# S4 state-space convolution followed by a gated recurrence with layer norms

A Trainium2 kernel in Tile, and a series of changes to it. Each change is traced through the code, then its result is given.

A setup phase discretises the state matrix, squares it seven times into `aps`, scales the vectors into `bm16` and stores the first 128 kernel taps behind 128 rows of zeros in the DRAM tile `kpad`. The main loop then handles 16 groups of 32 channels: TensorE convolves fp16 high/low pairs with `t0` and `m` through `mm3`, carries chunk states with `chain_in` and `chain_step`, and ScalarE applies Gelu before the rows go to `y_d`. While one group is convolved, the taps and normalised inputs of later groups and the gate weights are prepared in slots that rotate by tag. The last part reads `y_d` back, normalises it, adds the residual, and runs a gated recurrence over eight steps `t` before storing `out`. The framework tracks every read and write, places the semaphores, and passes a slot on when all accesses of its earlier tile are done.

## The inputs

The reference program's inputs, by name, type and shape:

~~~text
L0_attn_r: float32 [8, 2048, 512]
L0_attn_B_re: float32 [64]
L0_attn_B_im: float32 [64]
L0_attn_C_re: float32 [512, 64]
L0_attn_C_im: float32 [512, 64]
L0_attn_P_re: float32 [64]
L0_attn_P_im: float32 [64]
L0_attn_Q_re: float32 [64]
L0_attn_Q_im: float32 [64]
L0_attn_diag_re: float32 [64]
L0_attn_diag_im: float32 [64]
L0_attn_step: float32 [1]
L0_attn_D: float32 [1]
L0_ffn_wf: float32 [512, 512]
L0_ffn_uf: float32 [512, 512]
L0_ffn_bf: float32 [512]
L0_ffn_wi: float32 [512, 512]
L0_ffn_ui: float32 [512, 512]
L0_ffn_bi: float32 [512]
L0_ffn_wc: float32 [512, 512]
L0_ffn_uc: float32 [512, 512]
L0_ffn_bc: float32 [512]
L0_ffn_wo: float32 [512, 512]
L0_ffn_uo: float32 [512, 512]
L0_ffn_bo: float32 [512]
L0_ffn_in_c: float32 [512]
~~~

## The kernel

This version passes the check below.

~~~python
import math
from contextlib import ExitStack
import numpy as np
import concourse.bass as bass
import concourse.tile as tile
from concourse import mybir
from concourse._compat import with_exitstack
F16 = mybir.dt.float16
F32 = mybir.dt.float32
I32 = mybir.dt.int32
AF = mybir.ActivationFunctionType
ALU = mybir.AluOpType
AX = mybir.AxisListType
PSUM = bass.MemoryType.PSUM
DRAM = bass.MemoryType.DRAM
P = 128
L = 2048
H = 512
NB = 8
NS = 64
NJ = L // P
G = 32
NG = H // G
GB = G * NB
HS = 16
EPS = 1e-5
SC = 32.0
SW = 64.0
LEV = 7
TCKW = dict(schedule_with_timeline_sim=True)
KT = H // P
WS = (1, 4, 6, 8, 10, 11, 13, 14)
JF = 2
ND1 = 3
ND = (2, 2, 3, 3, 3, 3) + (5,) * 10
QRE, QIM, B1, B2, P1, P2, LRE, LIM, STEP, DD = range(10)
@with_exitstack
def s4_gated_block(ctx, tc, a, dbg=None):
    nc = tc.nc
    V, S, T, Q = nc.vector, nc.scalar, nc.tensor, nc.gpsimd
    dma = nc.sync.dma_start
    const = ctx.enter_context(tc.tile_pool(name="const", bufs=1))
    dram = ctx.enter_context(tc.tile_pool(name="dram", bufs=1, space=DRAM))
    kpad = dram.tile([2, H // HS, 2 * P, HS], F16, name="kpad")
    y_d = dram.tile([NJ, P, H // HS, NB, HS], F32, name="y_d")
    x1_d = dram.tile([NJ, P, NB, H], F32, name="x1_d")
    cst = const.tile([P, 2 * P + 3 * NJ + 2], F32, name="cst")
    dma(out=cst, in_=a["consts"])
    ident = cst[:, 0:P]
    jmat = cst[:, P : 2 * P]
    ccos = cst[:, 2 * P : 2 * P + NJ]
    csin = cst[:, 2 * P + NJ : 2 * P + 2 * NJ]
    cnco = cst[:, 2 * P + 2 * NJ : 2 * P + 3 * NJ]
    sg = cst[:, 2 * P + 3 * NJ : 2 * P + 3 * NJ + 1]
    nsg = cst[:, 2 * P + 3 * NJ + 1 : 2 * P + 3 * NJ + 2]
    kctx = ExitStack()
    kp = kctx.enter_context(tc.tile_pool(name="kp", bufs=1))
    pcol = kp.tile([P, 10], F32, name="pcol")
    dma(out=pcol, in_=a["pcol"])
    def col(i):
        return pcol[:, i : i + 1]
    at16 = kp.tile([P, 2, P], F16, name="at16")
    bm16 = kp.tile([P, 2, P], F16, name="bm16")
    aps = kp.tile([P, LEV + 1, 2, P], F16, name="aps")
    ch16 = kp.tile([P, 2, H], F16, name="ch16")
    unsc = const.tile([P, 1], F32, name="unsc")
    def split(hi, lo, src):
        S.activation(hi, src, AF.Copy)
        V.tensor_tensor(lo, src, hi, ALU.subtract)
    nhalf = const.tile([P, NB], F32, name="nhalf")
    V.memset(nhalf, -0.5)
    mu1 = kp.tile([P, NJ, NB], F32, name="mu1")
    rs1 = kp.tile([P, NJ, NB], F32, name="rs1")
    cb = kctx.enter_context(tc.tile_pool(name="cb", bufs=2))
    ectx, mctx, rctx, pctx = ExitStack(), ExitStack(), ExitStack(), ExitStack()
    ce = ectx.enter_context(tc.tile_pool(name="ce", bufs=1))
    cm = mctx.enter_context(tc.tile_pool(name="cm", bufs=1))
    cr = rctx.enter_context(tc.tile_pool(name="cr", bufs=2))
    xp = pctx.enter_context(tc.tile_pool(name="xs", bufs=2, side="right"))
    pm_ = kctx.enter_context(tc.tile_pool(name="pm", bufs=2, space=PSUM))
    with ExitStack() as sctx:
        sp = sctx.enter_context(tc.tile_pool(name="setup", bufs=1, side="right"))
        ps = sctx.enter_context(tc.tile_pool(name="setup_ps", bufs=2, space=PSUM))
        lamb = sp.tile([P, 2 * NS], F32, name="lamb")
        dma(out=lamb, in_=a["lamb"])
        prow = sp.tile([2, 3, 2, NS], F32, name="prow")
        dma(out=prow, in_=a["prow"])
        sg2 = sp.tile([2, 2], F32, name="sg2")
        dma(out=sg2, in_=a["sg2"])
        NQ = NJ
        dri = cb.tile([P, 2, NQ, NS], F32, name="dri", tag="m", bufs=4)
        ck = cb.tile([P, 3, H], F32, name="ck", tag="t0", bufs=3)
        craw, cs, kk = ck[:, 0], ck[:, 1], ck[:, 2]
        khz = cb.tile([P, 3, H], F16, name="khz", tag="t0", bufs=3)
        kh, zz = khz[:, 0:2], khz[0 : H // HS, 2]
        nc.scalar.dma_start(out=craw, in_=a["ct"])
        V.memset(zz, 0.0)
        for hl in range(2):
            nc.scalar.dma_start(out=kpad[hl, :, 0:P].rearrange("g (i t) h -> g i (t h)", i=4), in_=zz[:, None, :].to_broadcast([H // HS, 4, H]))
        stc = sp.tile([P, 1], F32, name="stc")
        V.tensor_scalar(stc, col(STEP), 1e-6, None, ALU.max)
        hs = sp.tile([P, 1], F32, name="hs")
        V.tensor_scalar(hs, stc, 0.5, None, ALU.mult)
        rhs_ = sp.tile([P, 1], F32, name="rhs_")
        V.reciprocal(rhs_, hs)
        lre = lamb[:, None, 0:NS].to_broadcast([P, NQ, NS])
        lim = lamb[:, None, NS:].to_broadcast([P, NQ, NS])
        nco = cnco[:, :, None].to_broadcast([P, NQ, NS])
        sth = sp.tile([P, NQ], F32, name="sth")
        V.tensor_scalar(sth, csin, rhs_, None, ALU.mult)
        dre, dim = dri[:, 0], dri[:, 1]
        V.tensor_tensor(dim, nco, lim, ALU.mult)
        Q.tensor_tensor(dre, nco, lre, ALU.mult)
        V.tensor_tensor(dim, dim, sth[:, :, None].to_broadcast([P, NQ, NS]), ALU.add)
        dss = cb.tile([P, 2, NQ, NS], F32, name="dss", tag="m", bufs=4)
        dsq, dsr = dss[:, 0], dss[:, 1]
        S.activation(dsq, dim, AF.Square)
        S.activation(dsr, dre, AF.Square)
        V.tensor_tensor(dsq, dsq, dsr, ALU.add)
        V.reciprocal(dsq, dsq)
        dcat = cb.tile([P, NQ, 2, NS], F32, name="dcat", tag="m", bufs=4)
        Q.tensor_tensor(dcat[:, :, 0, :], dre, dsq, ALU.mult)
        V.tensor_tensor(dcat[:, :, 1, :], dim, dsq, ALU.mult)
        wc = sp.tile([P, 4], F32, name="wc")
        tw = sp.tile([P, 1], F32, name="tw")
        sb2 = sp.tile([P, 1], F32, name="sb2")
        for i, (x1, x2) in enumerate(((B1, B2), (P1, P2))):
            V.tensor_scalar(sb2, col(x2), col(QIM), sg, ALU.mult, ALU.mult)
            V.scalar_tensor_tensor(wc[:, 2 * i : 2 * i + 1], col(x1), col(QRE), sb2, ALU.mult, ALU.add)
            V.tensor_scalar(tw, col(x2), col(QRE), nsg, ALU.mult, ALU.mult)
            V.scalar_tensor_tensor(wc[:, 2 * i + 1 : 2 * i + 2], col(x1), col(QIM), tw, ALU.mult, ALU.add)
        dT = cb.tile([P, NQ, P], F32, name="dT", tag="m", bufs=4)
        for q in range(0, NQ, 4):
            ptr = ps.tile([P, 4, P], F32, name="ptr")
            for i in range(4):
                T.transpose(ptr[:, i, :], dcat[:, q + i].rearrange("p c n -> p (c n)"), ident)
            (S.copy if q % 8 else V.tensor_copy)(dT[:, q : q + 4, :], ptr)
        pk = ps.tile([P, NQ, 4], F32, name="pk", tag="ptr")
        for q in range(NQ):
            T.matmul(pk[:, q, :], lhsT=dT[:, q, :], rhs=wc, start=True, stop=True)
        def cinv(out, z, n, tag):
            w = z.shape[-1]
            sq = sp.tile([n, 2, w], F32, name="sq" + tag)
            V.tensor_tensor(sq, z, z, ALU.mult)
            den = sp.tile([n, w], F32, name="den" + tag)
            V.tensor_tensor(den, sq[:, 0, :], sq[:, 1, :], ALU.add)
            V.reciprocal(den, den)
            V.tensor_tensor(out[:, 0, :], z[:, 0, :], den, ALU.mult)
            V.scalar_tensor_tensor(out[:, 1, :], z[:, 1, :], -1.0, den, ALU.mult, ALU.mult)
        def cmul(out, x, y, n, tag):
            w = x.shape[-1]
            t1 = sp.tile([n, 2, w], F32, name="t1" + tag, tag=f"t1_{n}_{w}")
            t2 = sp.tile([n, 2, w], F32, name="t2" + tag, tag=f"t2_{n}_{w}")
            V.tensor_tensor(t1, x, y, ALU.mult)
            V.tensor_tensor(out[:, 0, :], t1[:, 0, :], t1[:, 1, :], ALU.subtract)
            V.tensor_tensor(t2[:, 0, :], x[:, 0, :], y[:, 1, :], ALU.mult)
            V.tensor_tensor(t2[:, 1, :], x[:, 1, :], y[:, 0, :], ALU.mult)
            V.tensor_tensor(out[:, 1, :], t2[:, 0, :], t2[:, 1, :], ALU.add)
        kc = sp.tile([P, NQ, 4], F32, name="kc")
        V.tensor_tensor(kc, pk, ccos[:, :, None].to_broadcast([P, NQ, 4]), ALU.mult)
        kd = sp.tile([P, 2, NQ], F32, name="kd")
        V.tensor_scalar(kd[:, 0, :], kc[:, :, 2], 1.0, None, ALU.add)
        V.tensor_copy(kd[:, 1, :], kc[:, :, 3])
        kn = sp.tile([P, 2, NQ], F32, name="kn")
        V.tensor_copy(kn, kc[:, :, 0:2].rearrange("p q c -> p c q"))
        ki = sp.tile([P, 2, NQ], F32, name="ki")
        cinv(ki, kd, P, "h")
        kap = sp.tile([P, 2, NQ], F32, name="kap")
        cmul(kap, kn, ki, P, "i")
        e2i = sp.tile([P, 2, NQ], F32, name="e2i")
        V.tensor_copy(e2i, cst[:, 2 * P : 2 * P + 2 * NJ].rearrange("p (c q) -> p c q", c=2))
        ek = sp.tile([P, 2, NQ], F32, name="ek")
        cmul(ek, kap, e2i, P, "j")
        r8 = sp.tile([P, NQ, 8], F32, name="r8")
        V.tensor_copy(r8[:, :, 0:2].rearrange("p q c -> p c q"), e2i)
        V.tensor_copy(r8[:, :, 2:4].rearrange("p q c -> p c q"), ek)
        V.tensor_copy(r8[:, :, 4], csin)
        V.tensor_copy(r8[:, :, 5], cnco)
        V.tensor_copy(r8[:, :, 6], ek[:, 1, :])
        V.tensor_scalar(r8[:, :, 7], ek[:, 0, :], -1.0, None, ALU.mult)
        psum_s = ps.tile([8, 2 * NS], F32, name="psum_s", tag="ptr")
        for q in range(NQ):
            T.matmul(psum_s, lhsT=r8[:, q, :], rhs=dcat[:, q].rearrange("p c n -> p (c n)"), start=(q == 0), stop=(q == NQ - 1))
        s8 = sp.tile([8, 2, 2, NS], F32, name="s8")
        V.tensor_copy(s8, psum_s.rearrange("p (c n) -> p c n", c=2)[:, :, None, :].to_broadcast([8, 2, 2, NS]))
        psw = ps.tile([P, P], F32, name="pt")
        for c in range(2):
            T.matmul(psw[:, 0:4], lhsT=s8[:, c].rearrange("p d n -> p (d n)"), rhs=ident[0:8, 4 * c : 4 * c + 4], start=(c == 0), stop=(c == 1))
        cf = sp.tile([P, 4], F32, name="cf")
        V.tensor_scalar(cf[:, 0:1], col(B1), 1.0 / L, None, ALU.mult)
        V.tensor_scalar(cf[:, 1:2], col(B2), sg, 1.0 / L, ALU.mult, ALU.mult)
        V.tensor_scalar(cf[:, 2:3], col(P1), -1.0 / L, None, ALU.mult)
        V.tensor_scalar(cf[:, 3:4], col(P2), nsg, 1.0 / L, ALU.mult, ALU.mult)
        wprod = sp.tile([P, 4], F32, name="wprod")
        V.tensor_tensor(wprod, psw[:, 0:4], cf, ALU.mult)
        sq16 = cb.tile([P, 16, P], F32, name="sq16", tag="t0", bufs=3)
        vv = sq16[:, LEV + 1]
        V.tensor_reduce(vv[:, 0:1], wprod, AX.X, ALU.add)
        pq = sp.tile([2, 2, 2, NS], F32, name="pq")
        V.tensor_scalar(pq[:, 0, 0, :], prow[:, 0, 0, :], sg2[:, 0:1], None, ALU.mult)
        V.tensor_scalar(pq[:, 1, 1, :], prow[:, 1, 1, :], sg2[:, 0:1], None, ALU.mult)
        V.tensor_copy(pq[:, 0, 1, :], prow[:, 0, 1, :])
        V.tensor_copy(pq[:, 1, 0, :], prow[:, 1, 0, :])
        one_m = sp.tile([2, 2, NS], F32, name="one_m")
        hneg = sp.tile([P, 1], F32, name="hneg")
        V.tensor_scalar(hneg, hs, -1.0, None, ALU.mult)
        V.tensor_scalar(one_m[:, 0, :], prow[:, 2, 0, :], hneg[0:2], 1.0, ALU.mult, ALU.add)
        V.tensor_scalar(one_m[:, 1, :], prow[:, 2, 1, :], hneg[0:2], None, ALU.mult)
        dgr = sp.tile([2, 2, NS], F32, name="dgr")
        cinv(dgr, one_m, 2, "a")
        dgp = sp.tile([2, 2, NS], F32, name="dgp")
        cmul(dgp, dgr, pq[:, 0], 2, "b")
        bv = sp.tile([2, 2, NS], F32, name="bv")
        cmul(bv, dgr, pq[:, 1], 2, "c")
        qdp = sp.tile([2, 2, NS], F32, name="qdp")
        cmul(qdp, dgp, pq[:, 1], 2, "d")
        ssum = sp.tile([2, 2, 1], F32, name="ssum")
        V.tensor_reduce(ssum, qdp, AX.X, ALU.add)
        s1 = sp.tile([2, 2, 1], F32, name="s1")
        V.tensor_scalar(s1[:, 0, :], ssum[:, 0, :], hs[0:2], 1.0, ALU.mult, ALU.add)
        V.tensor_scalar(s1[:, 1, :], ssum[:, 1, :], hs[0:2], None, ALU.mult)
        s1i = sp.tile([2, 2, 1], F32, name="s1i")
        cinv(s1i, s1, 2, "e")
        V.tensor_scalar(s1i, s1i, stc[0:2], -1.0, ALU.mult, ALU.mult)
        av = sp.tile([2, 2, NS], F32, name="av")
        tav = sp.tile([2, 2, NS], F32, name="tav")
        V.tensor_scalar(tav[:, 0, :], dgp[:, 1, :], s1i[:, 1, :], None, ALU.mult)
        V.tensor_scalar(tav[:, 1, :], dgp[:, 0, :], s1i[:, 1, :], None, ALU.mult)
        V.scalar_tensor_tensor(av[:, 0, :], dgp[:, 0, :], s1i[:, 0, :], tav[:, 0, :], ALU.mult, ALU.subtract)
        V.scalar_tensor_tensor(av[:, 1, :], dgp[:, 1, :], s1i[:, 0, :], tav[:, 1, :], ALU.mult, ALU.add)
        V.tensor_scalar(bv[:, 1, :], bv[:, 1, :], -1.0, None, ALU.mult)
        omc = sp.tile([P, 2, 1], F32, name="omc")
        V.tensor_scalar(omc[:, 0, :], col(LRE), hneg, 1.0, ALU.mult, ALU.add)
        V.tensor_scalar(omc[:, 1, :], col(LIM), hneg, None, ALU.mult)
        dgc = sp.tile([P, 2, 1], F32, name="dgc")
        cinv(dgc, omc, P, "f")
        lc = sp.tile([P, 2, 1], F32, name="lc")
        V.tensor_scalar(lc[:, 0, :], col(LRE), stc, None, ALU.mult)
        V.tensor_scalar(lc[:, 1, :], col(LIM), stc, None, ALU.mult)
        dge = sp.tile([P, 2, 1], F32, name="dge")
        cmul(dge, dgc, lc, P, "g")
        ndge = sp.tile([P, 1], F32, name="ndge")
        V.tensor_scalar(ndge, dge[:, 1, :], -1.0, None, ALU.mult)
        def et(name):
            return sp.tile([P, P], F32, name=name, bufs=2)
        e, etr, atr = et("e"), et("etr"), sq16[:, 0]
        atrs = [atr]
        pe = ps.tile([P, P], F32, name="pe")
        T.matmul(pe, lhsT=av.rearrange("p c n -> p (c n)"), rhs=bv.rearrange("p c n -> p (c n)"), start=True, stop=True)
        pt = ps.tile([P, P], F32, name="pt")
        T.matmul(pt, lhsT=bv.rearrange("p c n -> p (c n)"), rhs=av.rearrange("p c n -> p (c n)"), start=True, stop=True)
        V.scalar_tensor_tensor(e, ident, dge[:, 0, :], pe, ALU.mult, ALU.add)
        V.scalar_tensor_tensor(e, jmat, dge[:, 1, :], e, ALU.mult, ALU.add)
        V.scalar_tensor_tensor(etr, ident, dge[:, 0, :], pt, ALU.mult, ALU.add)
        V.scalar_tensor_tensor(etr, jmat, ndge, etr, ALU.mult, ALU.add)
        V.tensor_tensor(atr, etr, ident, ALU.add)
        def keep_a(lv, e):
            af = et("af")
            Q.tensor_tensor(af, e, ident, ALU.add)
            split(aps[:, lv, 0, :], aps[:, lv, 1, :], af)
        def double_v(lv, atr):
            n = 1 << lv
            pv = ps.tile([P, P], F32, name="pe")
            T.matmul(pv[:, 0:n], lhsT=atr, rhs=vv[:, 0:n], start=True, stop=True)
            V.tensor_copy(vv[:, n : 2 * n], pv[:, 0:n])
        keep_a(0, e)
        for lv in range(1, LEV + 1):
            pe = ps.tile([P, P], F32, name="pe")
            T.matmul(pe, lhsT=atr, rhs=e, start=True, stop=True)
            pt = ps.tile([P, P], F32, name="pt")
            T.matmul(pt, lhsT=e, rhs=atr, start=True, stop=True)
            e2, etr2, atr2 = et("e"), et("etr"), sq16[:, lv]
            V.tensor_tensor(e2, pe, e, ALU.add)
            V.tensor_tensor(etr2, pt, etr, ALU.add)
            V.tensor_tensor(atr2, etr2, ident, ALU.add)
            e, etr, atr = e2, etr2, atr2
            double_v(lv - 1, atrs[-1])
            atrs.append(atr)
            keep_a(lv, e)
        split(at16[:, 0, :], at16[:, 1, :], atr)
        mx = sp.tile([P, 2], F32, name="mx")
        V.tensor_reduce(mx[:, 0:1], vv, AX.X, ALU.max, apply_absolute_value=True)
        V.tensor_scalar(mx[:, 1:2], col(DD), -1.0, None, ALU.mult)
        V.tensor_tensor(mx[:, 1:2], mx[:, 1:2], col(DD), ALU.max)
        V.tensor_scalar(mx[:, 1:2], mx[:, 1:2], SC / 16384.0, None, ALU.mult)
        mxx = sp.tile([P, 1], F32, name="mxx")
        V.tensor_tensor(mxx, mx[:, 0:1], mx[:, 1:2], ALU.max)
        V.tensor_scalar(mxx, mxx, 1e-30, None, ALU.max)
        pm = ps.tile([P, P], F32, name="pt")
        T.transpose(pm[0:1, :], mxx, ident)
        mrow = sp.tile([1, P], F32, name="mrow")
        V.tensor_reduce(mrow[:, 0:1], pm[0:1, :], AX.X, ALU.max)
        orow = sp.tile([1, P], F32, name="orow")
        V.memset(orow, 1.0)
        pm2 = ps.tile([P, P], F32, name="pe")
        T.matmul(pm2[:, 0:1], lhsT=orow, rhs=mrow[:, 0:1], start=True, stop=True)
        mall = sp.tile([P, 1], F32, name="mall")
        V.tensor_copy(mall, pm2[:, 0:1])
        V.tensor_scalar(mall.bitcast(I32), mall.bitcast(I32), 0x7F800000, None, ALU.bitwise_and)
        svi = sp.tile([P, 1], I32, name="svi")
        V.tensor_scalar(svi, mall.bitcast(I32), -1.0, float(253 << 23), ALU.mult, ALU.add)
        sv = svi.bitcast(F32)
        V.tensor_scalar(unsc, mall, 2.0 / SC, None, ALU.mult)
        vs = sq16[:, LEV + 2]
        V.tensor_scalar(vs, vv, sv, None, ALU.mult)
        pb = ps.tile([P, P], F32, name="pt")
        T.transpose(pb, vs, ident)
        split(bm16[:, 0, :], bm16[:, 1, :], pb)
        V.tensor_scalar(cs, craw, nsg, SC, ALU.mult, ALU.mult)
        split(ch16[:, 0, :], ch16[:, 1, :], cs)
        pkk = ps.tile([P, H], F32, name="ptr")
        T.matmul(pkk, lhsT=vs, rhs=cs, start=True, stop=True)
        V.tensor_copy(kk, pkk)
        dsc = sp.tile([P, 1], F32, name="dsc")
        V.tensor_scalar(dsc, col(DD), sv, SC, ALU.mult, ALU.mult)
        V.tensor_scalar(kk[0:1, :], kk[0:1, :], dsc[0:1], None, ALU.add)
        split(kh[:, 0, :], kh[:, 1, :], kk)
        for hl in range(2):
            dma(out=kpad[hl, :, P : 2 * P].rearrange("g t h -> t g h"), in_=kh[:, hl, :].rearrange("p (g h) -> p g h", h=HS))
    WORDER = (0, 1, 2, 4, 5, 6, 3, 7)
    wts, wls, wpool = {}, {}, {}
    def open_weights(n, bufs):
        wpool[n] = ctx.enter_context(tc.tile_pool(name=f"fw{n}", bufs=bufs, side="right", reuse_waits="tile"))
    def weight_load(w, k, n):
        wls[w, k] = wpool[n].tile([P, 2, H], F32, name="wl")
        d = dma(out=wls[w, k], in_=a["wt"][w, k : k + 2].rearrange("k p m -> p k m"))
        if w in WORDER[6:]:
            tc.keep_in_program_order(d)
    def weight_split(w, k, n):
        if w not in wts:
            i = WORDER.index(w)
            wts[w] = wpool[0 if i < 2 else 1 if i < 6 else 3].tile([P, 2, KT, H], F16, name=f"w{w}", bufs=1)
        hi, lo, wl = wts[w][:, 0, k : k + 2], wts[w][:, 1, k : k + 2], wls.pop((w, k))
        S.activation(hi, wl, AF.Copy, scale=SW)
        V.scalar_tensor_tensor(lo, wl, SW, hi, ALU.mult, ALU.subtract)
    def mm3(out, w, x, start=True, stop=True):
        T.matmul(out, lhsT=w(0), rhs=x(0), start=start, stop=False)
        T.matmul(out, lhsT=w(1), rhs=x(0), start=False, stop=False)
        T.matmul(out, lhsT=w(0), rhs=x(1), start=False, stop=stop)
    yrow = {}
    def yload(q, cj, tp, sl=slice(0, H // HS)):
        if (q, cj, tp) not in yrow:
            yrow[q, cj, tp] = FE.tile([P, H // HS, 2, HS], F32, name=f"y{cj}", bufs=1)
        dma(out=yrow[q, cj, tp][:, sl], in_=y_d[2 * q + cj, :, sl, 2 * tp : 2 * tp + 2])
    JQ = 8
    JP = 2
    MAN = {mybir.EngineType.PE, mybir.EngineType.Activation, mybir.EngineType.DVE, mybir.EngineType.Pool}
    with ExitStack() as cctx:
        px = cctx.enter_context(tc.tile_pool(name="px", bufs=3, space=PSUM, reuse_waits="tile"))
        py = cctx.enter_context(tc.tile_pool(name="py", bufs=3, space=PSUM, reuse_waits="tile"))
        us, xs_, ms, t0s, xgs, pxs, pys, ys = ({} for _ in range(8))
        def stats(j):
            HB, nd = NB // 2, ND[j]
            mv = xp.tile([P, NB, 2], F32, name="mv")
            sm = xp.tile([P, 3, NB], F32, name="sm")
            ve = xp.tile([P, NB], F32, name="ve")
            st = xp.tile([P, NB, 6], F32, name="st")
            xh = []
            for i in range(2):
                tag = ("y", "xg", "y", "xg", "u2")[(2 * j + i) % 5]
                xh.append((cr if tag == "xg" else ce if tag == "u2" else cb).tile([P, NG, HB, G], F32, name="xs", tag=tag, bufs=1 if tag == "u2" else 2))
                dma(out=xh[i], in_=a["xr"][j, :, :, i * HB : (i + 1) * HB])
            row = lambda b: xh[b // HB][:, :, b % HB, :]
            for b in range(nd):
                V.bn_stats(st[:, b, :], row(b))
                V.bn_aggr(mv[:, b, :], st[:, b, :])
            na = NB - nd
            for b in range(na):
                jk = xp.tile([P, NG, G], F16, name="jk", bufs=1)
                S.activation(jk, row(nd + b), AF.Copy, accum_out=sm[:, 0, b : b + 1])
            S.mul(sm[:, 1, 0:na], sm[:, 0, 0:na], -1.0 / H)
            for b in range(na):
                jk = xp.tile([P, NG, G], F16, name="jk", bufs=1)
                S.activation(jk, row(nd + b), AF.Square, bias=sm[:, 1, b : b + 1], accum_out=sm[:, 2, b : b + 1])
            Q.tensor_scalar(ve[:, 0:nd], mv[:, 0:nd, 1], EPS, None, ALU.add)
            Q.tensor_scalar(ve[:, nd:], sm[:, 2, 0:na], 1.0 / H, EPS, ALU.mult, ALU.add)
            Q.tensor_tensor(rs1[:, j, :], ve, nhalf, ALU.pow)
            Q.tensor_copy(mu1[:, j, 0:nd], mv[:, 0:nd, 0])
            Q.tensor_scalar(mu1[:, j, nd:], sm[:, 1, 0:na], -1.0, None, ALU.mult)
            xc = xp.tile([P, 2, NB, G], F32, name="xc")
            for i in range(2):
                bs = slice(i * HB, (i + 1) * HB)
                Q.tensor_tensor(xc[:, :, bs], xh[i][:, 0:2], mu1[:, None, j, bs, None].to_broadcast([P, 2, HB, G]), ALU.subtract)
            V.tensor_tensor(xc, xc, rs1[:, None, j, :, None].to_broadcast([P, 2, NB, G]), ALU.mult)
            for g in range(2):
                xv = xc[:, g].rearrange("p b h -> p h b")
                S.activation(us[g][:, j, 0], xv, AF.Copy)
                Q.tensor_tensor(us[g][:, j, 1], xv, us[g][:, j, 0], ALU.subtract)
        def load_x(g):
            us[g] = (cb, cr, ce)[g % 3].tile([P, NJ, 2, G, NB], F16, name="u", tag=f"u{g % 3}", bufs=1)
            for jq in range(NJ // JQ):
                xg = cr.tile([P, JQ, NB, G], F32, name="xg")
                dma(out=xg, in_=a["xr"][jq * JQ : (jq + 1) * JQ, :, g].rearrange("j p b h -> p j b h"))
                xgs[g, jq] = xg
        def norm_x(g, jp, part):
            if g not in us or not 0 <= jp < NJ // JP:
                return
            j0 = jp * JP
            js = slice(j0, j0 + JP)
            u, xg = us[g], xgs[g, j0 // JQ][:, j0 % JQ : j0 % JQ + JP]
            x3, xv = xg.rearrange("p j b h -> p (j b) h"), xg.rearrange("p j b h -> p j h b")
            bc = lambda m: m[:, js, :].rearrange("p j b -> p (j b)")[:, :, None].to_broadcast([P, JP * NB, G])
            if part == 0:
                Q.tensor_tensor(x3, x3, bc(mu1), ALU.subtract)
            elif part == 1:
                V.tensor_tensor(x3, x3, bc(rs1), ALU.mult)
            elif part == 2:
                S.activation(u[:, js, 0], xv, AF.Copy)
            else:
                (V if g == 2 else Q).tensor_tensor(u[:, js, 1], xv, u[:, js, 0], ALU.subtract)
        def chain_in(g, j):
            if j == 0:
                xs_[g] = (ce, cb)[g % 2].tile([P, NJ - 1, 2, GB], F16, name="x", bufs=1)
            u = us[g].rearrange("p j i h b -> p j i (h b)")
            pxs[g, j] = px.tile([P, GB], F32, name="pxt")
            mm3(pxs[g, j], lambda i: bm16[:, i, :], lambda i: u[:, j, i, :], stop=(j == 0))
        def chain_step(g, j):
            x, pxt = xs_[g], pxs.pop((g, j))
            if j:
                mm3(pxt, lambda i: at16[:, i, :], lambda i: x[:, j - 1, i, :], start=False)
            split(x[:, j, 0, :], x[:, j, 1, :], pxt)
        def load_taps(g):
            for sl in (2 * g, 2 * g + 1):
                t0 = cb.tile([P, 2, P, HS], F16, name="t0", bufs=3)
                base = kpad[:, sl, 1 : P + 1, :]
                tap = bass.AP(base.tensor, base.offset, [[HS, P], [2 * P * H, 2], [1, P * HS]])
                dma(out=t0.rearrange("p i t h -> p i (t h)"), in_=tap)
                t0s[sl] = t0
                m = cb.tile([P, 2, P, HS], F16, name="m", bufs=4)
                Q.tensor_copy(m[:, :, 0:4, :], mb[:, :, :, sl * HS : (sl + 1) * HS])
                ms[sl] = m
        def tap_step(sl, lv, k):
            m, n = ms[sl], 1 << lv
            kw = min(n, 512 // HS)
            pmt = pm_.tile([P, 512], F32, name="pmt")
            pv = pmt[:, 0 : kw * HS]
            mm3(pv, lambda i: aps[:, lv, i, :], lambda i: m[:, i, k : k + kw, :].rearrange("p k h -> p (k h)"))
            split(m[:, 0, n + k : n + k + kw, :].rearrange("p k h -> p (k h)"),
                  m[:, 1, n + k : n + k + kw, :].rearrange("p k h -> p (k h)"), pv)
        def tap_steps(g):
            steps = [(lv, k) for lv in range(2, LEV) for k in range(0, 1 << lv, min(1 << lv, 512 // HS))]
            return [(sl, lv, k) for lv, k in steps for sl in (2 * g, 2 * g + 1)]
        def conv_mm(g, c):
            u, x = us[g], xs_[g]
            if c % 2 == 0:
                pys[g] = py.tile([P, 4, NJ * NB], F32, name="pyt")
            for hg in (2 * c, 2 * c + 1):
                sl, hm = 2 * g + hg // HS, hg % HS
                t0, m = t0s[sl], ms[sl]
                o = pys[g][:, hg % 4, :]
                mm3(o, lambda i: t0[:, i, :, hm], lambda i: u[:, :, i, hg, :], stop=False)
                mm3(o[:, NB:], lambda i: m[:, i, :, hm], lambda i: x[:, :, i, hg * NB : (hg + 1) * NB], start=False)
        def conv_out(g, c4):
            h4 = c4 * 4 % HS
            if h4 == 0:
                ys[g] = cb.tile([P, NJ * NB, HS], F32, name="y")
            y = ys[g]
            S.activation(y[:, :, h4 : h4 + 4].rearrange("p c h -> p h c"), pys[g], AF.Gelu, scale=unsc)
            if h4 == HS - 4:
                sl = (g * G + c4 * 4) // HS
                dma(out=y_d[:, :, sl].rearrange("j p b h -> p j (b h)"), in_=y.rearrange("p (j b) h -> p j (b h)", b=NB))
        def conv_last(g):
            u, x = us[g], xs_[g]
            yt = {}
            for j0, j1, hn in ((0, JF, HS), (JF, NJ, 4)):
                n = j1 - j0
                for sl in (2 * g, 2 * g + 1):
                    t0, m = t0s[sl], ms[sl]
                    if j0 == 0:
                        yt[sl] = cb.tile([P, NJ * NB, HS], F32, name="y")
                    y = yt[sl][:, j0 * NB : j1 * NB]
                    for h0 in range(0, HS, hn):
                        pyt = py.tile([P, hn, n * NB], F32, name="pyt")
                        for hm in range(h0, h0 + hn):
                            hg = sl % 2 * HS + hm
                            o, c = pyt[:, hm - h0], NB if j0 == 0 else 0
                            mm3(o, lambda i: t0[:, i, :, hm], lambda i: u[:, j0:j1, i, hg, :], stop=False)
                            mm3(o[:, c:], lambda i: m[:, i, :, hm],
                                lambda i: x[:, max(j0 - 1, 0) : j1 - 1, i, hg * NB : (hg + 1) * NB], start=False)
                        S.activation(y[:, :, h0 : h0 + hn].rearrange("p c h -> p h c"), pyt, AF.Gelu, scale=unsc)
                    d = dma(out=y_d[j0:j1, :, sl].rearrange("j p b h -> p j (b h)"), in_=y.rearrange("p (j b) h -> p j (b h)", b=NB))
                if j0 == 0:
                    with tc.issue_after(d.ins):
                        for cj in range(2):
                            yload(0, cj, 0, slice(2 * g, 2 * g + 2))
        mb = cm.tile([P, 2, 4, H], F16, name="mb")
        for k in range(4):
            pmt = pm_.tile([P, 512], F32, name="pmt")
            lv, src = ((0, None), (0, 0), (1, 0), (1, 1))[k]
            mm3(pmt, lambda i: aps[:, lv, i, :], lambda i: ch16[:, i, :] if src is None else mb[:, i, src, :])
            split(mb[:, 0, k, :], mb[:, 1, k, :], pmt)
        for g in range(2):
            us[g] = (cb, cr, ce)[g % 3].tile([P, NJ, 2, G, NB], F16, name="u", tag=f"u{g % 3}", bufs=1)
        for j in range(NJ):
            stats(j)
            for g in range(2):
                if j < NJ - 1:
                    chain_in(g, j)
                    chain_step(g, j)
        for g in range(2):
            load_taps(g)
            for st_ in tap_steps(g):
                tap_step(*st_)
        pctx.close()
        wa = [(w, k, 0) for w in WORDER[:2] for k in (0, 2)]
        wb = [(w, k, i % 2) for i, (w, k) in enumerate((w, k) for w in WORDER[2:6] for k in (0, 2))]
        wjobs = {
            1: {4 * i: (wa[i - 1 : i] if i else [], wa[i : i + 1]) for i in range(4)},
            2: {1: (wa[3:], [])},
            NG - 3: {12: ([], wb[:1])},
            NG - 2: {0: ([], wb[1:2])},
        }
        for i, s_ in enumerate(WS):
            wjobs[NG - 2][s_] = (wb[i : i + 1], wb[i + 2 : i + 3])
        for g in range(NG):
            nxt, nn = g + 1 < NG, g < NG - 2
            ahead = g > 0 and nxt
            if g == 1:
                open_weights(0, 1)
            if g == NG - 2:
                rctx.close()
                open_weights(1, 1)
            if not nxt:
                ectx.close()
                FR = ctx.enter_context(tc.tile_pool(name="fr", bufs=1, side="right", reuse_waits="tile"))
                fcol = FR.tile([P, 4, KT], F32, name="fcol")
                dma(out=fcol, in_=a["fcol"])
                bo = FR.tile([P, H], F32, name="bo")
                dma(out=bo, in_=a["bo"])
                for cj in range(2):
                    yload(0, cj, 0, slice(2 * g - 2, 2 * g))
            with tc.manual_schedule(engines=MAN):
                if ahead:
                    load_taps(g + 1)
                    if g == NG - 2:
                        mctx.close()
                        FE = ctx.enter_context(tc.tile_pool(name="fe", bufs=1, side="right", reuse_waits="tile"))
                    taps = tap_steps(g + 1)
                    chain_in(g + 1, 0)
                if nn:
                    load_x(g + 2)
                if not nxt:
                    conv_last(g)
                    continue
                norms = [(k - lag, part) for k in range(NJ // JP + 1) for part, lag in ((0, 0), (2, 1), (1, 0), (3, 1))]
                for s_ in range(NJ):
                    if g == NG - 2 and s_ == 11:
                        for cj in range(2):
                            yload(0, cj, 0, slice(0, 2 * g))
                    if ahead and s_ < NJ - 1:
                        chain_step(g + 1, s_)
                    if s_ % 2 == 0 and s_:
                        conv_out(g, s_ // 2 - 1)
                    conv_mm(g, s_)
                    if ahead and 1 <= s_ <= 12:
                        tap_step(*taps[s_ - 1])
                    if ahead and s_ < NJ - 2:
                        chain_in(g + 1, s_ + 1)
                    if nn:
                        d = ND1 if g == 1 else 0
                        while norms and s_ >= d and (s_ == NJ - 1 or len(norms) > 4 + 2 * NJ * (NJ - 1 - s_) // (NJ - d)):
                            norm_x(g + 2, *norms.pop(0))
                    if g in wjobs:
                        for (w, kk_, n) in wjobs[g].get(s_, ((), ()))[0]:
                            weight_split(w, kk_, n)
                        for (w, kk_, n) in wjobs[g].get(s_, ((), ()))[1]:
                            weight_load(w, kk_, n)
                conv_out(g, NJ // 2 - 1)
    kctx.close()
    FT = ctx.enter_context(tc.tile_pool(name="ft", bufs=2, reuse_waits="tile"))
    FW2 = wpool[3] = ctx.enter_context(tc.tile_pool(name="fw3", bufs=1, reuse_waits="tile"))
    pz = ctx.enter_context(tc.tile_pool(name="pz", bufs=1, space=PSUM, reuse_waits="tile"))
    pg = ctx.enter_context(tc.tile_pool(name="pg", bufs=3, space=PSUM, reuse_waits="tile"))
    def lnstat(src, tag):
        n = len(src)
        st = FT.tile([P, n, 6], F32, name="st" + tag)
        mv = FT.tile([P, n, 2], F32, name="mv" + tag, bufs=4)
        for i, v in enumerate(src):
            V.bn_stats(st[:, i], v)
        for i in range(n):
            V.bn_aggr(mv[:, i], st[:, i])
        rs = FT.tile([P, n], F32, name="rs" + tag, bufs=4)
        V.tensor_scalar(rs, mv[:, :, 1], EPS, None, ALU.add)
        Q.tensor_tensor(rs, rs, nhalf[:, 0:n], ALU.pow)
        return [(mv[:, i, 0:1], rs[:, i : i + 1]) for i in range(n)]
    x1s, xts, xns, c16, cst_ = {}, {}, {}, {}, {}
    NQB = NJ // 2
    BP = 2 * P
    def prep(q, t, cjs=(0, 1)):
        for cj in cjs:
            if t % 2 == 0 and (q or t):
                yload(q, cj, t // 2)
        xv, yv = {}, {}
        for cj in cjs:
            r = FR.tile([P, H], F32, name=f"xr{cj}")
            dma(out=r, in_=a["r"][t, (2 * q + cj) * P : (2 * q + cj + 1) * P])
            xv[cj] = r.rearrange("p (g h) -> p g h", h=HS)
            yv[cj] = yrow[q, cj, t // 2][:, :, t % 2]
        for cj, (mu, rs) in zip(cjs, lnstat(yv.values(), "y")):
            x1 = x1s[q, t, cj] = FT.tile([P, H], F32, name="x1", bufs=4)
            x1v = x1.rearrange("p (g h) -> p g h", h=HS)
            V.tensor_scalar(x1v, yv[cj], mu, rs, ALU.subtract, ALU.mult)
            V.tensor_tensor(x1v, x1v, xv[cj], ALU.add)
            dma(out=x1_d[2 * q + cj, :, t], in_=x1)
    def norm(q, t, cjs=(0, 1)):
        x1 = [x1s.pop((q, t, cj)) for cj in cjs]
        for i, (mu, rs) in enumerate(lnstat(x1, "x")):
            xn = xns[q, t, cjs[i]] = FT.tile([P, H], F32, name="xn", bufs=4)
            V.tensor_scalar(xn, x1[i], mu, rs, ALU.subtract, ALU.mult)
    def turn(q, t, cjs=(0, 1)):
        if (q, t) not in xts:
            xts[q, t] = FT.tile([P, 2, KT, BP], F16, name="xt", bufs=11)
        xt = xts[q, t]
        for cj in cjs:
            xn = xns.pop((q, t, cj))
            pt = pz.tile([P, KT, P], F32, name="pt", tag="pz" if (q, cj) == (0, 1) else "pt")
            for k in range(KT):
                T.transpose(pt[:, k], xn[:, k * P : (k + 1) * P], ident)
            cs = slice(cj * P, (cj + 1) * P)
            split(xt[:, 0, :, cs], xt[:, 1, :, cs], pt)
    def scan(q, t, mr=range(KT)):
        xt = xts[q, t]
        for m in mr:
            ms = slice(m * P, (m + 1) * P)
            pfi = pg.tile([P, 2, BP], F32, name="pfi")
            pgg = pg.tile([P, BP], F32, name="pgg")
            outs = (pfi[:, 0], pfi[:, 1], pgg)
            for gt in range(3):
                for k in range(KT):
                    mm3(outs[gt], lambda i: wts[gt][:, i, k, ms], lambda i: xt[:, i, k], start=(k == 0 and gt != 1), stop=(t == 0 and k == KT - 1 and gt != 0))
            if t:
                for gt in range(3):
                    for k in range(KT):
                        mm3(outs[gt], lambda i: wts[4 + gt][:, i, k, ms], lambda i: c16[q, t - 1, k][:, i], start=False, stop=(k == KT - 1 and gt != 0))
            bs = bias if t else bias0
            gate = []
            for gt in range(3):
                r = FT.tile([P, BP], F32, name=f"gate{gt}")
                S.activation(r, outs[gt], AF.Tanh, scale=gsc[gt], bias=bs[:, gt, m : m + 1])
                gate.append(r)
            cd = cst_[q, t, m] = FT.tile([P, BP], F32, name=f"cd{m}")
            ch = c16[q, t, m] = FT.tile([P, 2, BP], F16, name=f"ch{m}")
            a2 = FT.tile([P, BP], F32, name="a2")
            if t:
                V.scalar_tensor_tensor(a2, gate[0], 1.0, cst_[q, t - 1, m], ALU.add, ALU.mult)
            else:
                V.tensor_scalar(a2, gate[0], 1.0, c0d[:, m : m + 1], ALU.add, ALU.mult)
            V.scalar_tensor_tensor(gate[1], gate[1], 1.0, gate[2], ALU.add, ALU.mult)
            V.scalar_tensor_tensor(cd, a2, 0.5, gate[1], ALU.mult, ALU.add)
            S.activation(ch[:, 0], cd, AF.Copy, scale=0.5)
            V.scalar_tensor_tensor(ch[:, 1], cd, 0.5, ch[:, 0], ALU.mult, ALU.subtract)
    uo = {}
    def zbank(q):
        if q < NQB - 1:
            return pz.tile([P, H], F32, name="pz")
        return pg.tile([P, 2, BP], F32, name="pfi").rearrange("p a b -> p (a b)")
    def last(q):
        for cj in range(2):
            cs = slice(cj * P, (cj + 1) * P)
            z = zbank(q)
            for k in range(KT):
                mm3(z, lambda i: c16[q, NB - 1, k][:, i, cs], lambda i: wts[7][:, i, k], start=(k == 0), stop=(k == KT - 1))
            u_ = FT.tile([P, H], F32, name=f"uo{cj}", bufs=1)
            V.tensor_tensor(u_, z, bo, ALU.add)
            uo[q, cj] = u_
    def head(q, t):
        hv = []
        for cj in range(2):
            cs = slice(cj * P, (cj + 1) * P)
            z = zbank(q)
            for k in range(KT):
                mm3(z, lambda i: xts[q, t][:, i, k, cs], lambda i: wts[3][:, i, k], start=(k == 0), stop=(k == KT - 1))
            h = FT.tile([P, H], F32, name="h", bufs=4)
            V.tensor_tensor(h, z, uo[q, cj], ALU.add)
            S.activation(h, h, AF.Tanh, scale=1.0 / SW)
            hv.append(h)
        apart = (q, t) == (NQB - 1, NB - 1)
        for cj, (mu, rs) in enumerate(lnstat(hv[:1], "h1") + lnstat(hv[1:], "h1") if apart else lnstat(hv, "h")):
            x1r = FT.tile([P, H], F32, name="x1r", **(dict(tag="x1", bufs=4) if q == NQB - 1 and cj else dict(bufs=3)))
            dma(out=x1r, in_=x1_d[2 * q + cj, :, t])
            V.tensor_scalar(hv[cj], hv[cj], mu, rs, ALU.subtract, ALU.mult)
            (V if (q, t) >= (NQB - 1, NB - 2) else Q).tensor_tensor(x1r, x1r, hv[cj], ALU.add)
            dma(out=a["out"][2 * q + cj, :, t], in_=x1r)
    V.tensor_scalar(bo, bo, SW, None, ALU.mult)
    gsc = (0.5 / SW, 0.5 / SW, 1.0 / SW)
    bias = FR.tile([P, 3, KT], F32, name="bias")
    V.tensor_scalar(bias[:, 0:2], fcol[:, 0:2], 0.5, None, ALU.mult)
    V.tensor_copy(bias[:, 2], fcol[:, 2])
    c0h = FR.tile([P, 2, KT], F16, name="c0h")
    V.tensor_copy(c0h[:, 0], fcol[:, 3])
    V.tensor_tensor(c0h[:, 1], fcol[:, 3], c0h[:, 0], ALU.subtract)
    c0d = FR.tile([P, KT], F32, name="c0d")
    V.tensor_scalar(c0d, fcol[:, 3], 2.0, None, ALU.mult)
    bias0 = FR.tile([P, 3, KT], F32, name="bias0")
    with tc.manual_schedule(engines=MAN):
        pc0 = pz.tile([P, H], F32, name="pz")
        for gt in range(3):
            for m in range(KT):
                o = pc0[:, gt * KT + m : gt * KT + m + 1]
                for k in range(KT):
                    mm3(o, lambda i: wts[4 + gt][:, i, k, m * P : (m + 1) * P], lambda i: c0h[:, i, k : k + 1],
                        start=(k == 0), stop=(k == KT - 1))
        prep(0, 0)
        norm(0, 0)
        for gt in range(3):
            V.scalar_tensor_tensor(bias0[:, gt], pc0[:, gt * KT : (gt + 1) * KT], gsc[gt], bias[:, gt], ALU.mult, ALU.add)
        turn(0, 0)
        prep(0, 1)
        norm(0, 1)
        scan(0, 0, (0, 1, 2))
        turn(0, 1)
        scan(0, 0, (3,))
        prep(0, 2)
        norm(0, 2)
        scan(0, 1, (0, 1, 2))
        turn(0, 2)
        scan(0, 1, (3,))
        prep(0, 3)
        norm(0, 3)
        turn(0, 3)
    AHEAD = 2
    steps = [(q, t) for q in range(NQB) for t in range(NB)]
    for i, (q, t) in enumerate(steps):
        if 1 < i < len(steps) - AHEAD:
            prep(*steps[i + AHEAD])
            norm(*steps[i + AHEAD])
            turn(*steps[i + AHEAD])
        if i > 1:
            scan(q, t)
        if i == 2:
            for w in WORDER[6:]:
                for k in (0, 2):
                    weight_load(w, k, k // 2)
                    weight_split(w, k, k // 2)
        if q:
            head(q - 1, t)
        if t == NB - 1:
            last(q)
    for t in range(NB):
        head(NQB - 1, t)
_CONSTS = {}
def _constants():
    if not _CONSTS:
        th = np.pi * (np.arange(L).reshape(P, NJ)) / L
        c = np.cos(th)
        c.reshape(-1)[L // 2] = 0.0
        s = np.sin(th)
        eye = np.eye(P)
        jm = np.zeros((P, P))
        jm[:NS, NS:] = -np.eye(NS)
        jm[NS:, :NS] = np.eye(NS)
        sgn = np.concatenate([-np.ones(NS), np.ones(NS)])[:, None]
        _CONSTS["consts"] = np.concatenate([eye, jm, c, s, -c, sgn, -sgn], axis=1).astype(np.float32)
        _CONSTS["sg2"] = np.array([[1.0, 0.0], [-1.0, 0.0]], np.float32)
    return _CONSTS
def _arrays(d):
    g = lambda n: np.asarray(d[n], dtype=np.float32)
    a = dict(_constants())
    dup = lambda v: np.concatenate([v, v])
    pair = lambda u, v: np.concatenate([u, v])
    qr, qi = g("L0_attn_Q_re"), g("L0_attn_Q_im")
    br, bi = g("L0_attn_B_re"), g("L0_attn_B_im")
    pr, pi = g("L0_attn_P_re"), g("L0_attn_P_im")
    lr, li = g("L0_attn_diag_re"), g("L0_attn_diag_im")
    a["pcol"] = np.stack(
        [dup(qr), dup(qi), pair(br, bi), pair(bi, br), pair(pr, pi), pair(pi, pr), dup(lr), dup(li),
         np.broadcast_to(g("L0_attn_step"), (P,)), np.broadcast_to(g("L0_attn_D"), (P,))], axis=1)
    a["lamb"] = np.broadcast_to(pair(lr, li), (P, 2 * NS))
    a["prow"] = np.stack([np.stack([np.stack([pr, pi]), np.stack([qr, qi]), np.stack([lr, li])]),
                          np.stack([np.stack([pi, pr]), np.stack([qi, qr]), np.stack([lr, li])])])
    a["ct"] = np.concatenate([g("L0_attn_C_re").T, g("L0_attn_C_im").T], axis=0)
    r = g("L0_attn_r").reshape(NB, NJ, P, NG, G)
    a["xr"] = r[:, :, ::-1].transpose(1, 2, 3, 0, 4)
    w = np.stack([g("L0_ffn_" + n) for n in ("wf", "wi", "wc", "wo", "uf", "ui", "uc", "uo")])
    a["wt"] = w.transpose(0, 2, 1).reshape(8, KT, P, H)
    a["fcol"] = np.stack([g("L0_ffn_" + n).reshape(KT, P) for n in ("bf", "bi", "bc", "in_c")]).transpose(2, 0, 1)
    a["bo"] = np.broadcast_to(g("L0_ffn_bo"), (P, H))
    a["r"] = g("L0_attn_r")
    return {k: np.ascontiguousarray(v) for k, v in a.items()}
def kernel(**inputs):
    import concourse.bacc as bacc
    from concourse.bass_utils import run_bass_kernel_spmd
    nc = bacc.Bacc("TRN2", target_bir_lowering=False, num_devices=1)
    arrays = {f"in_{k}": v for k, v in _arrays(inputs).items()}
    a = {k[3:]: nc.dram_tensor(k, v.shape, mybir.dt.from_np(v.dtype), kind="ExternalInput").ap() for k, v in arrays.items()}
    a["out"] = nc.dram_tensor("out", (NJ, P, NB, H), F32, kind="ExternalOutput").ap()
    with tile.TileContext(nc, **TCKW) as tc:
        s4_gated_block(tc, a)
    r = run_bass_kernel_spmd(nc, [arrays], core_ids=[0])
    return np.ascontiguousarray(r.results[0]["out"].transpose(2, 0, 1, 3)).reshape(NB, L, H)
~~~

## The check

Each version is built for the chip and then run in the instruction-level simulator with its race detector on. The run must end, and the outputs must be finite and agree with the reference within bounds. A version can fail by a data race (a PSUM bank conflict among them), a semaphore race, a deadlock, NaN or inf, wrong values, a read of memory that it has not written, or a refusal by the build. The simulator fills memory that was never written with NaN and refuses most reads of bytes that still belong to an earlier tile. Tile gives a tile its slot at its first write; tiles of one tag take their slots in the order in which the code first writes them, while other ready work may be reordered; a deadlock over slots is found when the kernel is built.

## Change 1, to the kernel above

~~~diff
--- before.py
+++ after.py
@@ -267,14 +267,13 @@
         for lv in range(1, LEV + 1):
             pe = ps.tile([P, P], F32, name="pe")
             T.matmul(pe, lhsT=atr, rhs=e, start=True, stop=True)
-            pt = ps.tile([P, P], F32, name="pt")
+            pt = ps.tile([P, P], F32, name="pt", bufs=1)
             T.matmul(pt, lhsT=e, rhs=atr, start=True, stop=True)
             e2, etr2, atr2 = et("e"), et("etr"), sq16[:, lv]
             V.tensor_tensor(e2, pe, e, ALU.add)
             V.tensor_tensor(etr2, pt, etr, ALU.add)
             V.tensor_tensor(atr2, etr2, ident, ALU.add)
             e, etr, atr = e2, etr2, atr2
-            double_v(lv - 1, atrs[-1])
             atrs.append(atr)
             keep_a(lv, e)
         split(at16[:, 0, :], at16[:, 1, :], atr)
~~~

The change gives the `pt` tile in the squaring loop `bufs=1` and removes that loop's call `double_v(lv - 1, atrs[-1])`. Two things are to be checked: whether the `pt` tag, also allocated with the pool's two buffers elsewhere, still hands over its slots without a deadlock, and whether every column of `vv` is written before the `mx` reduction and the scaling into `vs` read it.

The pool is opened with `bufs=2` as `ps = sctx.enter_context(tc.tile_pool(name="setup_ps", bufs=2, space=PSUM))`. Two requests stand before the loop: `psw = ps.tile([P, P], F32, name="pt")`, and the `pt` that receives the product of `bv` and `av`. Both take the pool's default, so the tag `pt` owns two slots. Tiles of one tag share one set of slots, and a tag has one count. On trip `lv = 1` the loop asks for the same tag with `bufs=1`, so two counts, 2 and 1, stand for one tag. The request itself is inconsistent, before any question of waiting arises.

`vv` has 128 columns. `V.tensor_reduce(vv[:, 0:1], wprod, AX.X, ALU.add)` writes column 0. `double_v` with levels 0 to 6 wrote columns 1 to 127, and its only call is gone. The `mx` reduction and the scaling into `vs` would read 127 unwritten columns.

That second fault needs a running kernel. The `ps.tile` line is reached while the kernel is still being built, so the build stops there first.

Verdict: the build refuses it.

Result: the version was refused by the build.

~~~text
AssertionError: In a pool, same tags must have the same bufs, align_bytes and offset, but bufs 1 != 2 or align_bytes 32 != 32 or offset None != None for pt
  line 787, in kernel: s4_gated_block(tc, a)
  line 270, in s4_gated_block: pt = ps.tile([P, P], F32, name="pt", bufs=1)
~~~

## Change 2, to the kernel above

~~~diff
--- before.py
+++ after.py
@@ -407,7 +407,7 @@
             elif part == 2:
                 S.activation(u[:, js, 0], xv, AF.Copy)
             else:
-                (V if g == 2 else Q).tensor_tensor(u[:, js, 1], xv, u[:, js, 0], ALU.subtract)
+                Q.tensor_tensor(u[:, js, 1], xv, u[:, js, 0], ALU.subtract)
         def chain_in(g, j):
             if j == 0:
                 xs_[g] = (ce, cb)[g % 2].tile([P, NJ - 1, 2, GB], F16, name="x", bufs=1)
@@ -556,10 +556,13 @@
                         tap_step(*taps[s_ - 1])
                     if ahead and s_ < NJ - 2:
                         chain_in(g + 1, s_ + 1)
+                    k = s_ // 2
                     if nn:
-                        d = ND1 if g == 1 else 0
-                        while norms and s_ >= d and (s_ == NJ - 1 or len(norms) > 4 + 2 * NJ * (NJ - 1 - s_) // (NJ - d)):
-                            norm_x(g + 2, *norms.pop(0))
+                        for part, lag in ((0, 0), (2, 1)) if s_ % 2 == 0 else ((1, 0), (3, 1)):
+                            norm_x(g + 2, k - lag, part)
+                        if s_ == NJ - 1:
+                            norm_x(g + 2, k, 2)
+                            norm_x(g + 2, k, 3)
                     if g in wjobs:
                         for (w, kk_, n) in wjobs[g].get(s_, ((), ()))[0]:
                             weight_split(w, kk_, n)
~~~

The change moves the last `norm_x` part for group 2 from `V` to `Q` and replaces the paced `norms` queue with calls fixed by the parity of `s_`. Two things are to be checked: whether every `jp` gets parts 0 to 3 exactly once and in order, and whether the first writes to `us[g + 2]` and its `xg` tiles can take their slots without a deadlock.

`s_` runs from 0 to 15 with `k = s_ // 2`, and `norm_x` returns unless `0 <= jp < NJ // JP`, which is 0 to 7. Even steps call part 0 for `k` and part 2 for `k - 1`; odd steps call part 1 for `k` and part 3 for `k - 1`. For `jp` 0 to 6 the parts fall at steps 2jp, 2jp+1, 2jp+2 and 2jp+3. For `jp` 7, parts 0 and 1 fall at steps 14 and 15, and the two calls under `s_ == NJ - 1` add parts 2 and 3. Each part comes once, in order, and its operands lie in SBUF, which `Q` can access.

`us[g + 2]` shares its single slot with `us[g - 1]`, last read by `conv_mm` in group g−1; its first write is part 2 at step 2 of group g. `load_x` takes both `xg` slots, whose holders were last read at steps 9 and 15 of group g−1. For g = 0 the earlier holders in `u2` and `xg` are the tiles of `stats`, already consumed. Every awaited access stands earlier in the code, so no circle forms.

Verdict: it passes the check.

Result: the version passed the check.

## Change 3, on top of change 2

~~~diff
--- before.py
+++ after.py
@@ -29,10 +29,7 @@
 LEV = 7
 TCKW = dict(schedule_with_timeline_sim=True)
 KT = H // P
-WS = (1, 4, 6, 8, 10, 11, 13, 14)
-JF = 2
-ND1 = 3
-ND = (2, 2, 3, 3, 3, 3) + (5,) * 10
+ND = (2, 2, 3, 3, 3, 3) + (5, 5) * 5
 QRE, QIM, B1, B2, P1, P2, LRE, LIM, STEP, DD = range(10)
 @with_exitstack
 def s4_gated_block(ctx, tc, a, dbg=None):
@@ -460,25 +457,24 @@
                 sl = (g * G + c4 * 4) // HS
                 dma(out=y_d[:, :, sl].rearrange("j p b h -> p j (b h)"), in_=y.rearrange("p (j b) h -> p j (b h)", b=NB))
         def conv_last(g):
-            u, x = us[g], xs_[g]
+            u, x, JH = us[g], xs_[g], NJ // 2
             yt = {}
-            for j0, j1, hn in ((0, JF, HS), (JF, NJ, 4)):
-                n = j1 - j0
+            for j0 in (0, JH):
                 for sl in (2 * g, 2 * g + 1):
                     t0, m = t0s[sl], ms[sl]
                     if j0 == 0:
-                        yt[sl] = cb.tile([P, NJ * NB, HS], F32, name="y")
-                    y = yt[sl][:, j0 * NB : j1 * NB]
-                    for h0 in range(0, HS, hn):
-                        pyt = py.tile([P, hn, n * NB], F32, name="pyt")
-                        for hm in range(h0, h0 + hn):
+                        yt[sl] = cb.tile([P, 2, JH * NB, HS], F32, name="y")
+                    y = yt[sl][:, j0 // JH]
+                    for h8 in range(0, HS, 8):
+                        pyt = py.tile([P, 8, JH * NB], F32, name="pyt")
+                        for hm in range(h8, h8 + 8):
                             hg = sl % 2 * HS + hm
-                            o, c = pyt[:, hm - h0], NB if j0 == 0 else 0
-                            mm3(o, lambda i: t0[:, i, :, hm], lambda i: u[:, j0:j1, i, hg, :], stop=False)
+                            o, c = pyt[:, hm - h8], NB if j0 == 0 else 0
+                            mm3(o, lambda i: t0[:, i, :, hm], lambda i: u[:, j0 : j0 + JH, i, hg, :], stop=False)
                             mm3(o[:, c:], lambda i: m[:, i, :, hm],
-                                lambda i: x[:, max(j0 - 1, 0) : j1 - 1, i, hg * NB : (hg + 1) * NB], start=False)
-                        S.activation(y[:, :, h0 : h0 + hn].rearrange("p c h -> p h c"), pyt, AF.Gelu, scale=unsc)
-                    d = dma(out=y_d[j0:j1, :, sl].rearrange("j p b h -> p j (b h)"), in_=y.rearrange("p (j b) h -> p j (b h)", b=NB))
+                                lambda i: x[:, max(j0 - 1, 0) : j0 + JH - 1, i, hg * NB : (hg + 1) * NB], start=False)
+                        S.activation(y[:, :, h8 : h8 + 8].rearrange("p c h -> p h c"), pyt, AF.Gelu, scale=unsc)
+                    d = dma(out=y_d[j0 : j0 + JH, :, sl].rearrange("j p b h -> p j (b h)"), in_=y.rearrange("p (j b) h -> p j (b h)", b=NB))
                 if j0 == 0:
                     with tc.issue_after(d.ins):
                         for cj in range(2):
@@ -507,11 +503,10 @@
         wjobs = {
             1: {4 * i: (wa[i - 1 : i] if i else [], wa[i : i + 1]) for i in range(4)},
             2: {1: (wa[3:], [])},
-            NG - 3: {12: ([], wb[:1])},
-            NG - 2: {0: ([], wb[1:2])},
+            NG - 2: {i + i // 2: ([], wb[i : i + 1]) for i in range(8)},
         }
-        for i, s_ in enumerate(WS):
-            wjobs[NG - 2][s_] = (wb[i : i + 1], wb[i + 2 : i + 3])
+        for i in range(8):
+            wjobs[NG - 2].setdefault(i + i // 2 + 3, ([], []))[0].append(wb[i])
         for g in range(NG):
             nxt, nn = g + 1 < NG, g < NG - 2
             ahead = g > 0 and nxt
@@ -535,6 +530,8 @@
                     if g == NG - 2:
                         mctx.close()
                         FE = ctx.enter_context(tc.tile_pool(name="fe", bufs=1, side="right", reuse_waits="tile"))
+                        for cj in range(2):
+                            yload(0, cj, 0, slice(0, 2 * g))
                     taps = tap_steps(g + 1)
                     chain_in(g + 1, 0)
                 if nn:
@@ -542,11 +539,7 @@
                 if not nxt:
                     conv_last(g)
                     continue
-                norms = [(k - lag, part) for k in range(NJ // JP + 1) for part, lag in ((0, 0), (2, 1), (1, 0), (3, 1))]
                 for s_ in range(NJ):
-                    if g == NG - 2 and s_ == 11:
-                        for cj in range(2):
-                            yload(0, cj, 0, slice(0, 2 * g))
                     if ahead and s_ < NJ - 1:
                         chain_step(g + 1, s_)
                     if s_ % 2 == 0 and s_:
~~~

The change splits `conv_last` into equal halves, reschedules the weight loads and splits in group `NG - 2`, and moves the `yload` of slices `0` to `2 * g` to that group's start. Two things are to be checked: whether each `wl` slot is split before its pool's next `weight_load` overwrites it, and whether those slices of `y_d` are written, and the `FE` space free, when `yload` runs.

`fw0` and `fw1` have one `wl` slot each, and `wb[i]` uses pool `i % 2`. Loads fall at steps 0, 1, 3, 4, 6, 7, 9, 10 and splits at 3, 4, 6, 7, 9, 10, 12, 13. Within a step the splits are written before the loads, so `wb[0]` is split at step 3 just ahead of the load of `wb[2]`, and each later pair follows at the same distance. The reads by `S` and `V` release the slot that the next load awaits.

With g = 14 the moved `yload` covers slices 0 to 27. Group g stores slices 2g and 2g+1, so groups 0 to 13 have issued all 28, and the tracked tile `y_d` makes the read wait. `FE` opens after `load_taps(15)`, the last reader of `mb`, and after `mctx.close()`; `y0` and `y1` have a slot each. Slices 28 to 31 follow in group 15.

In `conv_last`, `pyt` is 8 × 64 × 4 = 2048 bytes, one bank. The state ranges `0:7` and `7:15` fill 56 and 64 columns, and the first half stores chunks 0 and 1 before their load.

Verdict: it passes the check.

Result: the version passed the check.

## Change 4, on top of change 2

~~~diff
--- before.py
+++ after.py
@@ -407,7 +407,7 @@
             elif part == 2:
                 S.activation(u[:, js, 0], xv, AF.Copy)
             else:
-                Q.tensor_tensor(u[:, js, 1], xv, u[:, js, 0], ALU.subtract)
+                (V if g == 2 else Q).tensor_tensor(u[:, js, 1], xv, u[:, js, 0], ALU.subtract)
         def chain_in(g, j):
             if j == 0:
                 xs_[g] = (ce, cb)[g % 2].tile([P, NJ - 1, 2, GB], F16, name="x", bufs=1)
@@ -542,11 +542,7 @@
                 if not nxt:
                     conv_last(g)
                     continue
-                norms = [(k - lag, part) for k in range(NJ // JP + 1) for part, lag in ((0, 0), (2, 1), (1, 0), (3, 1))]
                 for s_ in range(NJ):
-                    if g == NG - 2 and s_ == 11:
-                        for cj in range(2):
-                            yload(0, cj, 0, slice(0, 2 * g))
                     if ahead and s_ < NJ - 1:
                         chain_step(g + 1, s_)
                     if s_ % 2 == 0 and s_:
~~~

The change returns the last `norm_x` part for group 2 to `V` and deletes the unused `norms` list and the `yload` at `s_ == 11` of group `NG - 2`. Two things are to be checked: whether the subtraction on `V` stays ordered after the `S` write of `u[:, js, 0]`, and whether all slices of `yrow[0, cj, 0]` are loaded before `prep(0, 0)` reads them.

Part 2 of `norm_x` is `S.activation(u[:, js, 0], xv, AF.Copy)`, and part 3 subtracts `u[:, js, 0]` from `xv`. Every call of part 3 follows part 2 of its `jp` in the code. The read after write is tracked across engines, so the subtraction on `V` waits for `S`. The `norms` list had no reader. This place holds.

`prep(0, 0)` has q = t = 0, so `if t % 2 == 0 and (q or t)` loads nothing, and `yv[cj] = yrow[q, cj, t // 2][:, :, t % 2]` spans 32 slices. The loads left are `slice(2 * g - 2, 2 * g)` with g = 15, slices 28 and 29, and slices 30 and 31 in `conv_last`. Slices 0 to 27 have no writer.

About 143 KiB lie below `cm`, and `fw0` and `fw1` hold 56 KiB. The Trainium skill's page "SBUF — State Buffer" gives about 208 KiB as usable, so the two 4 KiB tiles of `FE` lie over the closed `mb`. `V.bn_stats(st[:, i], v)` on `y0` reads bytes still belonging to `mb`.

Verdict: it reads memory that it has not written, or goes out of bounds.

Result: the version read memory that it had not written, or went out of bounds.

~~~text
RuntimeError: Attempt to read data for sbuf tensor y0_8507 (id: 523) accessed memory that's potentially conflicting with
  - mb_523 (line 486, id: 112)
~~~

## Change 5, to the kernel above

~~~diff
--- before.py
+++ after.py
@@ -92,11 +92,8 @@
         ck = cb.tile([P, 3, H], F32, name="ck", tag="t0", bufs=3)
         craw, cs, kk = ck[:, 0], ck[:, 1], ck[:, 2]
         khz = cb.tile([P, 3, H], F16, name="khz", tag="t0", bufs=3)
-        kh, zz = khz[:, 0:2], khz[0 : H // HS, 2]
+        kh, zz = khz[:, 0:2], khz[:, 2]
         nc.scalar.dma_start(out=craw, in_=a["ct"])
-        V.memset(zz, 0.0)
-        for hl in range(2):
-            nc.scalar.dma_start(out=kpad[hl, :, 0:P].rearrange("g (i t) h -> g i (t h)", i=4), in_=zz[:, None, :].to_broadcast([H // HS, 4, H]))
         stc = sp.tile([P, 1], F32, name="stc")
         V.tensor_scalar(stc, col(STEP), 1e-6, None, ALU.max)
         hs = sp.tile([P, 1], F32, name="hs")
@@ -138,6 +135,16 @@
         pk = ps.tile([P, NQ, 4], F32, name="pk", tag="ptr")
         for q in range(NQ):
             T.matmul(pk[:, q, :], lhsT=dT[:, q, :], rhs=wc, start=True, stop=True)
+        pq = sp.tile([2, 2, 2, NS], F32, name="pq")
+        V.tensor_scalar(pq[:, 0, 0, :], prow[:, 0, 0, :], sg2[:, 0:1], None, ALU.mult)
+        V.tensor_scalar(pq[:, 1, 1, :], prow[:, 1, 1, :], sg2[:, 0:1], None, ALU.mult)
+        V.tensor_copy(pq[:, 0, 1, :], prow[:, 0, 1, :])
+        V.tensor_copy(pq[:, 1, 0, :], prow[:, 1, 0, :])
+        one_m = sp.tile([2, 2, NS], F32, name="one_m")
+        hneg = sp.tile([P, 1], F32, name="hneg")
+        V.tensor_scalar(hneg, hs, -1.0, None, ALU.mult)
+        V.tensor_scalar(one_m[:, 0, :], prow[:, 2, 0, :], hneg[0:2], 1.0, ALU.mult, ALU.add)
+        V.tensor_scalar(one_m[:, 1, :], prow[:, 2, 1, :], hneg[0:2], None, ALU.mult)
         def cinv(out, z, n, tag):
             w = z.shape[-1]
             sq = sp.tile([n, 2, w], F32, name="sq" + tag)
~~~

The change removes the memset of `zz` and the DMAs from it into `kpad`, and adds an earlier copy of the code that builds `pq`, `one_m` and `hneg`. Two things are to be checked: whether the second `pq`, `one_m` and `hneg` tiles can take their single slots with no later read of the first, and whether everything `load_taps` reads from `kpad` has been written.

`sp` has `bufs=1`, so `pq`, `one_m` and `hneg` are each allocated twice in one slot. The first `pq` receives four writes and no read; the first `hneg` is read only by the two writes of the first `one_m`. `cinv(dgr, one_m, 2, "a")` and the `cmul` calls that read `pq` stand after the second allocation and use the second tiles. For its slot, each second tile waits only for earlier `V` instructions, so this place holds.

`kpad` has 256 rows of taps per slice. One write remains in the code, `dma(out=kpad[hl, :, P : 2 * P]...)`, covering rows 128 to 255; the removed DMAs from `zz` covered rows 0 to 127. In `load_taps` the source starts at `kpad[:, sl, 1 : P + 1, :]`, and partition p begins `HS` elements further per step and runs `P * HS` elements, which is rows p+1 to p+128.

Partition 0 thus takes rows 1 to 128, of which 127 were never written; partition p takes 127−p such rows. The first `dma` into `t0`, for slice 0, reads this NaN fill out of `kpad`. On a chip the causal zeros would be missing and leftover DRAM data would enter the convolution.

Verdict: it produces NaN or inf.

Result: the version produced NaN or inf.

~~~text
NonfiniteError: kpad_60 has 260096 nan elements, 49.609375%
~~~

## Change 6, on top of change 3

~~~diff
--- before.py
+++ after.py
@@ -29,6 +29,8 @@
 LEV = 7
 TCKW = dict(schedule_with_timeline_sim=True)
 KT = H // P
+YS = 11
+WS = (1, 2, 4, 6, 8, 10, 12, 14)
 ND = (2, 2, 3, 3, 3, 3) + (5, 5) * 5
 QRE, QIM, B1, B2, P1, P2, LRE, LIM, STEP, DD = range(10)
 @with_exitstack
@@ -404,7 +406,7 @@
             elif part == 2:
                 S.activation(u[:, js, 0], xv, AF.Copy)
             else:
-                Q.tensor_tensor(u[:, js, 1], xv, u[:, js, 0], ALU.subtract)
+                (V if g == 2 else Q).tensor_tensor(u[:, js, 1], xv, u[:, js, 0], ALU.subtract)
         def chain_in(g, j):
             if j == 0:
                 xs_[g] = (ce, cb)[g % 2].tile([P, NJ - 1, 2, GB], F16, name="x", bufs=1)
@@ -503,10 +505,11 @@
         wjobs = {
             1: {4 * i: (wa[i - 1 : i] if i else [], wa[i : i + 1]) for i in range(4)},
             2: {1: (wa[3:], [])},
-            NG - 2: {i + i // 2: ([], wb[i : i + 1]) for i in range(8)},
+            NG - 3: {12: ([], wb[:1])},
+            NG - 2: {0: ([], wb[1:2])},
         }
-        for i in range(8):
-            wjobs[NG - 2].setdefault(i + i // 2 + 3, ([], []))[0].append(wb[i])
+        for i, s_ in enumerate(WS):
+            wjobs[NG - 2][s_] = (wb[i : i + 1], wb[i + 2 : i + 3])
         for g in range(NG):
             nxt, nn = g + 1 < NG, g < NG - 2
             ahead = g > 0 and nxt
@@ -530,8 +533,6 @@
                     if g == NG - 2:
                         mctx.close()
                         FE = ctx.enter_context(tc.tile_pool(name="fe", bufs=1, side="right", reuse_waits="tile"))
-                        for cj in range(2):
-                            yload(0, cj, 0, slice(0, 2 * g))
                     taps = tap_steps(g + 1)
                     chain_in(g + 1, 0)
                 if nn:
@@ -540,6 +541,9 @@
                     conv_last(g)
                     continue
                 for s_ in range(NJ):
+                    if g == NG - 2 and s_ == YS:
+                        for cj in range(2):
+                            yload(0, cj, 0, slice(0, 2 * g))
                     if ahead and s_ < NJ - 1:
                         chain_step(g + 1, s_)
                     if s_ % 2 == 0 and s_:
~~~

The change puts group 2's last `norm_x` part on `V`, paces the late weight jobs by a new `WS`, and moves the large `yload` to step `YS` of group `NG - 2`. Two things are to be checked: whether each `weight_split` consumes its `wl` tile before the next `weight_load` into that pool, and whether `yload` fills slices `0` to `2 * g` of `yrow` before `prep(0, 0)` reads them.

`wb[i]` uses pool `i % 2`, with one `wl` slot each in `fw0` and `fw1`. `wb[0]` is loaded at step 12 of group 13 into `fw0`, whose previous `wl` was split in group 2. `wb[1]` is loaded at step 0 of group 14, after `open_weights(1, 1)`. Entry i of `WS` then splits `wb[i]` and afterwards loads `wb[i + 2]`, which has the same pool: steps 1, 2, 4, 6, 8 and 10 do both, and steps 12 and 14 only split. Each load therefore follows, in code, the two reads of `wl` by `S` and `V` that release its slot.

At step 11 of group 14, `slice(0, 2 * g)` is slices 0 to 27. Groups 0 to 13 issued their `y_d` stores earlier, two slices each, and the tracked read waits for them. `FE` has been open since the start of that group, after the last read of `mb`. Slices 28 and 29 and then 30 and 31 follow in group 15, so all 32 have a writer before `prep(0, 0)`.

The subtraction now on `V` reads `u[:, js, 0]` after the tracked write by `S`.

Verdict: it passes the check.

Result: the version passed the check.
